# A change to a kernel

A Trainium2 kernel in raw Bass. Each change is traced through the code before it is run; then its result is given, and at the end why.

## The inputs

From the reference program:

~~~python
kernel_name = 'mk_gnn_preln_d2_gnn_r32_d6fd5d'
~~~

The reference program's inputs, by name, type and shape:

~~~text
x: float32 [256, 512]
src: int32 [4352]
dst: int32 [4352]
edge_attr_20: float32 [4352, 20]
edge_attr_4: float32 [4352, 4]
edge_weight: float32 [4352]
L0_gnn_weight: float32 [512, 512]
L0_gnn_bias: float32 [512]
L1_gnn_w_in2f_s: float32 [128, 32]
L1_gnn_w_in2f_v: float32 [128, 32]
L1_gnn_W1: float32 [20, 32]
L1_gnn_b1: float32 [32]
L1_gnn_W2: float32 [32, 192]
L1_gnn_b2: float32 [192]
L1_gnn_w_f2o1_s: float32 [64, 128]
L1_gnn_w_f2o1_v: float32 [64, 128]
L1_gnn_w_f2o2_s: float32 [128, 128]
L1_gnn_w_f2o2_v: float32 [128, 128]
~~~

## The kernel

This version passes the check below.

~~~python
import concourse.bass as bass
from concourse import mybir
from contextlib import ExitStack
def gnn_preln_kernel(nc, x, idx, dst_row, f_t, yr, w0, bias0, w1, w2, b2, w_in, w_o1s, w_o1vt, w_o2s, w_o2v,
                     iota_eye, ident_iota, out):
    fp32 = mybir.dt.float32
    fp32r = mybir.dt.float32r
    bf16 = mybir.dt.bfloat16
    i32 = mybir.dt.int32
    ALU = mybir.AluOpType
    ACT = mybir.ActivationFunctionType
    P = 128
    N, D = x.shape
    NH = N // P
    KD = D // P
    T = idx.shape[1] // 2
    E = T * P
    TG = 4
    NG = (T + TG - 1) // TG
    F = w1.shape[1] // TG
    B = w_in.shape[0]
    C = 4 * F
    S = 8
    KF = f_t.shape[0]
    RG = 3
    RW = 4
    POOL_FILTERS = (1, 2, 3)
    LATE = NG - 1
    WARM = 11
    PT = T - 4
    LN_EPS = 1e-5
    IS3 = 3.0 ** -0.5
    SB = B ** -0.5
    SF = (2 * F) ** -0.5
    def tiles(g):
        return min(TG, T - TG * g)
    ctx = ExitStack()
    with ctx:
        def sb(name, shape, dt=fp32):
            return ctx.enter_context(nc.sbuf_tensor(name, shape, dt))
        def sem(name):
            return ctx.enter_context(nc.semaphore(name))
        x_sb = sb("x_sb", [P, NH, D])
        idx_sb = sb("idx_sb", [P, 2 * T], i32)
        dst_bc = sb("dst_bc", [P, E], i32)
        f_sb = sb("f_sb", [KF, NG * P])
        yr_sb = sb("yr_sb", [P, T, 5])
        w0_sb = sb("w0_sb", [P, KD, D])
        b0_sb = sb("b0_sb", [P, D])
        w1_sb = sb("w1_sb", [KF, P])
        w2_sb = sb("w2_sb", [P, 2 * P])
        w2_hi = sb("w2_hi", [P, 2 * P], fp32r)
        w2_lo = sb("w2_lo", [P, 2 * P], fp32r)
        b2_sb = sb("b2_sb", [96, P])
        win_sb = sb("win_sb", [B, 2 * F])
        o1s_sb = sb("o1s_sb", [2 * F, B])
        o1vt_sb = sb("o1vt_sb", [B, P])
        o2s_sb = sb("o2s_sb", [B, B])
        o2v_sb = sb("o2v_sb", [B, B])
        id_iota = sb("id_iota", [P, P + NH])
        id_sb, iota_c = id_iota[:, 0:P], id_iota[:, P:P + NH]
        ie_sb = sb("ie_sb", [P, 1 + NH, N], bf16)
        iota_r, eye_sb = ie_sb[:, 0, :], ie_sb[:, 1:1 + NH, :]
        idf = sb("idf", [P, 2 * T])
        idb = sb("idb", [P, P], bf16)
        dst_b = sb("dst_b", [P, E], bf16)
        Os = sb("Os", [P, T, N], bf16)
        onehot_dst = sb("onehot_dst", [P, T * N], bf16)
        Od = onehot_dst[:, :].rearrange("p (t n) -> p t n", t=T)
        OdT = onehot_dst[:, :].rearrange("p (a e) -> p a e", a=NH)
        OsR = sb("OsR", [P, RG, TG, N], fp32r)
        st6 = sb("st6", [P, NH, 6])
        mv1 = sb("mv1", [P, NH, 2])
        h1 = sb("h1", [P, NH, D])
        h1T = sb("h1T", [P, NH, KD, P])
        xb = sb("xb", [P, NH, D])
        ve = sb("ve", [P, NH])
        neghalf = sb("neghalf", [P, 2 * NH])
        CI = sb("CI", [P, NH, N], bf16)
        A = sb("A", [P, NH, N])
        deg = sb("deg", [P, 2 * NH])
        scales = sb("scales", [P, 2 * NH])
        dinv, s1 = scales[:, 0:NH], scales[:, NH:2 * NH]
        hWs = sb("hWs", [P, NH, D])
        x1 = sb("x1", [P, NH, D])
        xsum = sb("xsum", [P, NH])
        sq = sb("sq", [P, NH])
        h2, h2T = h1, h1T
        ve2 = sb("ve2", [P, NH])
        s2 = sb("s2", [P, NH])
        Hr = sb("Hr", [P, NH, C])
        Hp = [sb(f"Hp{i}", [P, NH, C], bf16) for i in range(3)]
        za = sb("za", [P, NG * P])
        hX = sb("hX", [P, NG * P], fp32r)
        hY = sb("hY", [P, NG * P], fp32r)
        ones = sb("ones", [96, P], bf16)
        b2h = sb("b2h", [96, P], bf16)
        b2m = sb("b2m", [96, P], bf16)
        b2r = sb("b2r", [96, P])
        b2p = sb("b2p", [96, P], bf16)
        y = sb("y", [P, T, 4])
        Wsb = w0_sb
        warmup = sb("warmup", [P, 512], bf16)
        WY = sb("WY", [P, T, S * F])
        late = dst_bc[:].bitcast(fp32)
        M = late[:, 0:RG * TG * S * F].rearrange("p (o b t n) -> p o b t n", o=RG, b=2, t=TG)
        tmp = late[:, RG * TG * S * F:RG * TG * (S + 3) * F].rearrange("p (o t n) -> p o t n", o=RG, t=TG)
        Mh = sb("Mh", [P, RG, 2, TG, 4 * F], fp32r)
        Ml = sb("Ml", [P, RG, 2, TG, 4 * F], fp32r)
        aggT = sb("aggT", [P, 2, N])
        wc_sb = sb("wc_sb", [P, B])
        ta, te, te2, os1T = (za[:, i * N:(i + 1) * N] for i in range(4))
        o_sb = x_sb
        warm = sb("warm", [P, 1])
        bank = [ctx.enter_context(nc.psum_tensor(f"bank{i}", [P, 512], fp32)) for i in range(8)]
        bT = bank[2][:, :].bitcast(bf16)
        (d_x, d_idx, d_dst, d_f, d_yr, d_w0, d_b0, d_w1, d_w2, d_b2, d_win, d_o1s, d_o1v, d_o2s, d_o2v, d_id,
         d_ie, d_out) = [sem("dma_" + n) for n in
                         "x idx dst f yr w0 b0 w1 w2 b2 win o1s o1v o2s o2v id ie out".split()]
        names = ("half warmup idf idb st mv1 ve h1 tp1 h1T hW onehot onehot_p adj CI CT A degve scales hWs0 hWs1 L0 xb x1 "
                 "h2 tp2 h2T0 h2T1 sq ve2 s2 H Hp0 Hr Hp1 Hp2 z zabs zexp zln hT hhi hlo w2hi w2lo ones b2h b2r b2m b2p W Wsb y WYp WYd dstb OdT "
                 "OsR G prod part MA MB MhA MhB MlA MlB MlA_late MlB_late scat scatA aggA aggT wc wcs o1 os1 ta te tl rl os1T fin os2 ov o")
        q = {n: sem("s_" + n) for n in names.split()}
        zb = (bank[2], bank[3], bank[7])
        gbank = (bank[0], bank[1], bank[7])
        def weighted(g):
            own = [i for i in range(NG) if (i in POOL_FILTERS) == (g in POOL_FILTERS)]
            return q["WYp" if g in POOL_FILTERS else "WYd"], own.index(g) + 1
        def weight_filters(eng, wait_ge, g):
            t0, n = TG * g, tiles(g)
            w = Wsb[:, g % RW, 0:n * P].rearrange("p (t k f) -> p t k f", t=n, k=4)
            wy = WY[:, t0:t0 + n, :].rearrange("p t (k f) -> p t k f", k=S)
            yv = y[:, t0:t0 + n, 1:4].unsqueeze(3).broadcast_to((P, n, 3, F))
            y0 = y[:, t0:t0 + n, 0:1].unsqueeze(3).broadcast_to((P, n, 2, F))
            wait_ge(q["Wsb"], g + 1)
            wait_ge(q["y"], 1)
            eng.tensor_tensor(wy[:, :, 0:8:4, :], w[:, :, 0:2, :], y0, ALU.mult)
            eng.tensor_tensor(wy[:, :, 1:4, :], w[:, :, 2:3, :].broadcast_to((P, n, 3, F)), yv, ALU.mult)
            eng.tensor_tensor(wy[:, :, 5:8, :], w[:, :, 3:4, :].broadcast_to((P, n, 3, F)), yv,
                              ALU.mult).then_inc(weighted(g)[0], 1)
        block = ctx.enter_context(nc.Block())
        @block.sync
        def _(sp):
            sp.dma_start(idx_sb[:], idx).then_inc(d_idx, 16)
            sp.dma_start(w1_sb[:], w1).then_inc(d_w1, 16)
            sp.dma_start(x_sb[:, :, :], x.rearrange("(a p) d -> p a d", p=P)).then_inc(d_x, 16)
            sp.dma_start(w0_sb[:, :, :], w0.rearrange("(k p) n -> p k n", p=P)).then_inc(d_w0, 16)
            sp.dma_start(b0_sb[:], bias0.broadcast_to((P, D))).then_inc(d_b0, 16)
            sp.dma_start(win_sb[:], w_in).then_inc(d_win, 16)
            sp.dma_start(o1s_sb[:], w_o1s).then_inc(d_o1s, 16)
            sp.dma_start(dst_bc[:], dst_row.broadcast_to((P, E))).then_inc(d_dst, 16)
            sp.dma_start(o1vt_sb[:], w_o1vt).then_inc(d_o1v, 16)
            sp.dma_start(o2s_sb[:], w_o2s).then_inc(d_o2s, 16)
            sp.dma_start(o2v_sb[:], w_o2v).then_inc(d_o2v, 16)
            for a in range(NH):
                sp.wait_ge(q["ov"], a + 1)
                sp.dma_start(out[a * P:(a + 1) * P, B:], o_sb[:, a, B:]).then_inc(d_out, 16)
            sp.wait_ge(d_out, 16 * (NH + 1))
        @block.scalar
        def _(act):
            act.dma_start(ie_sb[:, :, :], iota_eye).then_inc(d_ie, 16)
            act.dma_start(f_sb[:], f_t).then_inc(d_f, 16)
            act.dma_start(id_iota[:], ident_iota).then_inc(d_id, 16)
            act.dma_start(w2_sb[:], w2).then_inc(d_w2, 16)
            act.dma_start(b2_sb[:], b2).then_inc(d_b2, 16)
            act.dma_start(yr_sb[:, :, :], yr).then_inc(d_yr, 16)
            nc.scalar.preload_act_table_set("natural_log_exp_and_others")
            def absolute(c):
                lo, hi = 512 * c, min(512 * (c + 1), NG * P)
                act.wait_ge(q["z"], c + 1)
                nc.scalar.activation(za[:, lo:hi], zb[c][:, 0:hi - lo], ACT.Abs).then_inc(q["zabs"], 1)
            absolute(0)
            for a in range(NH):
                act.wait_ge(q["tp1"], a + 1)
                nc.scalar.activation(h1T[:, a, :, :], bank[(6, 1)[a]][:, :], ACT.Copy).then_inc(q["h1T"], 1)
            absolute(1)
            absolute(2)
            act.wait_ge(q["zabs"], 3)
            nc.scalar.activation(za[:], za[:], ACT.Exp, scale=-1.0).then_inc(q["zexp"], 1)
            act.wait_ge(q["zexp"], 1)
            act.wait_ge(q["half"], 1)
            nc.scalar.activation(za[:], za[:], ACT.Ln, bias=warm[:, 0:1], scale=0.5).then_inc(q["zln"], 1)
            act.wait_ge(d_w2, 16)
            nc.scalar.activation(w2_hi[:], w2_sb[:], ACT.Copy).then_inc(q["w2hi"], 1)
            act.wait_ge(q["hT"], 3)
            nc.scalar.activation(hX[0:64, :], za[0:64, :], ACT.Copy).then_inc(q["hhi"], 1)
            nc.scalar.activation(hY[64:128, :], za[64:128, :], ACT.Copy).then_inc(q["hhi"], 1)
            act.wait_ge(d_dst, 16)
            nc.scalar.activation(dst_b[:], dst_bc[:], ACT.Copy).then_inc(q["dstb"], 1)
            def scatter_onehots(g):
                t0, n = TG * g, tiles(g)
                act.wait_ge(q["onehot"], 2 * min(t0 + n, PT))
                if t0 + n > PT:
                    act.wait_ge(q["onehot_p"], 2 * (t0 + n - PT))
                if g >= RG:
                    act.wait_ge(q["scat"], g - RG + 1)
                nc.scalar.activation(OsR[:, g % RG, 0:n, :], Os[:, t0:t0 + n, :], ACT.Copy).then_inc(q["OsR"], 1)
            for g in range(RG):
                scatter_onehots(g)
            def filters_out(g):
                act.wait_ge(q["W"], g + 1)
                if g == 0:
                    act.wait_ge(q["hW"], NH)
                if g >= RW:
                    act.wait_ge(*weighted(g - RW))
                n = tiles(g)
                nc.scalar.activation(Wsb[:, g % RW, 0:n * P], bank[3 - g % 2][:, 0:n * P], ACT.Copy).then_inc(q["Wsb"], 1)
            filters_out(0)
            act.wait_ge(q["scales"], 1)
            nc.scalar.activation(hWs[:, 0, :], bank[0][:, :], ACT.Copy, scale=s1[:, 0:1]).then_inc(q["hWs0"], 1)
            for g in range(1, 4):
                filters_out(g)
            act.wait_ge(q["h2"], 1)
            nc.scalar.activation(za[:, 0:D], h2[:, 0, :], ACT.Square, accum_out=sq[:, 0:1]).then_inc(q["sq"], 1)
            act.wait_ge(q["tp2"], 1)
            nc.scalar.activation(h2T[:, 0, :, :], bank[6][:, :], ACT.Relu).then_inc(q["h2T0"], 1)
            act.wait_ge(q["h2"], 2)
            act.wait_ge(q["sq"], 1)
            nc.scalar.activation(za[:, 0:D], h2[:, 1, :], ACT.Square, accum_out=sq[:, 1:2]).then_inc(q["sq"], 1)
            for g in range(4, 7):
                filters_out(g)
            for g in range(NG):
                n = tiles(g)
                o = g % RG
                act.wait_ge(q["MB"], g + 1)
                if g >= RG:
                    act.wait_ge(q["scat"], g - RG + 1)
                nc.scalar.activation(Mh[:, o, 1, 0:n, :], M[:, o, 1, 0:n, :], ACT.Copy).then_inc(q["MhB"], 1)
                act.wait_ge(q["MA"], g + 1)
                nc.scalar.activation(Mh[:, o, 0, 0:n, :], M[:, o, 0, 0:n, :], ACT.Copy).then_inc(q["MhA"], 1)
                if g == 1:
                    act.wait_ge(q["wc"], 1)
                    nc.scalar.activation(wc_sb[:], bank[6][:, 0:B], ACT.Copy, scale=SF * SB).then_inc(q["wcs"], 1)
                if 1 <= g and g + RG - 1 < NG:
                    scatter_onehots(g + RG - 1)
                if g in (0, 3):
                    filters_out({0: 7, 3: 8}[g])
            act.wait_ge(q["scat"], NG)
            nc.scalar.activation(aggT[:, 1, :], bank[5][:, 0:N], ACT.Copy).then_inc(q["aggT"], 1)
            act.wait_ge(q["os1"], 1)
            nc.scalar.activation(ta[:], bank[2][:, 0:N], ACT.Abs, scale=SF).then_inc(q["ta"], 1)
            act.wait_ge(q["ta"], 1)
            nc.scalar.activation(te[:], ta[:], ACT.Exp, scale=-1.0).then_inc(q["te"], 1)
            act.wait_ge(q["te"], 1)
            nc.scalar.activation(ta[:], te[:], ACT.Ln, bias=warm[:, 0:1], scale=0.5).then_inc(q["tl"], 1)
            act.wait_ge(q["o"], NH)
            act.dma_start(out.rearrange("(a p) d -> p a d", p=P)[:, :, 0:B], o_sb[:, :, 0:B]).then_inc(d_out, 16)
        @block.gpsimd
        def _(pool):
            nc.gpsimd.memset(warm[:], 0.5).then_inc(q["half"], 1)
            nc.gpsimd.memset(neghalf[:], -0.5).then_inc(q["half"], 1)
            nc.gpsimd.memset(ones[:], 1.0).then_inc(q["ones"], 1)
            pool.wait_ge(d_ie, 16)
            pool.wait_ge(q["idf"], 1)
            for t in range(PT, T):
                nc.gpsimd.tensor_scalar(Os[:, t, :], iota_r, idf[:, t:t + 1], None, ALU.is_equal).then_inc(q["onehot_p"], 1)
                nc.gpsimd.tensor_scalar(Od[:, t, :], iota_r, idf[:, T + t:T + t + 1], None,
                                        ALU.is_equal).then_inc(q["onehot_p"], 1)
            pool.wait_ge(d_b2, 16)
            nc.gpsimd.tensor_copy(b2h[:], b2_sb[:]).then_inc(q["b2h"], 1)
            pool.wait_ge(q["b2h"], 1)
            nc.gpsimd.tensor_tensor(b2r[:], b2_sb[:], b2h[:], ALU.subtract).then_inc(q["b2r"], 1)
            pool.wait_ge(q["b2r"], 1)
            nc.gpsimd.tensor_copy(b2m[:], b2r[:]).then_inc(q["b2m"], 1)
            pool.wait_ge(q["b2m"], 1)
            nc.gpsimd.tensor_copy(b2p[0:32, :], b2h[0:32, :]).then_inc(q["b2p"], 1)
            pool.wait_ge(q["b2p"], 1)
            nc.gpsimd.tensor_copy(b2p[32:64, :], b2m[32:64, :]).then_inc(q["b2p"], 1)
            pool.wait_ge(q["b2p"], 2)
            nc.gpsimd.tensor_tensor(b2p[64:96, :], b2r[64:96, :], b2m[64:96, :], ALU.subtract).then_inc(q["b2p"], 1)
            pool.wait_ge(q["b2p"], 3)
            pool.wait_ge(d_yr, 16)
            nc.gpsimd.tensor_tensor(y[:, :, :], yr_sb[:, :, 0:4], yr_sb[:, :, 4:5].broadcast_to((P, T, 4)),
                                    ALU.mult).then_inc(q["y"], 1)
            pool.wait_ge(d_b0, 16)
            pool.wait_ge(d_x, 16)
            nc.gpsimd.tensor_tensor(xb[:, :, :], x_sb[:, :, :], b0_sb[:].unsqueeze(1).broadcast_to((P, NH, D)),
                                    ALU.add).then_inc(q["xb"], 1)
            pool.wait_ge(q["degve"], 1)
            pool.wait_ge(q["half"], 2)
            nc.gpsimd.tensor_tensor(scales[:], deg[:], neghalf[:], ALU.pow).then_inc(q["scales"], 1)
            weight_filters(nc.gpsimd, pool.wait_ge, 1)
            weight_filters(nc.gpsimd, pool.wait_ge, 2)
            pool.wait_ge(q["sq"], NH)
            nc.gpsimd.tensor_scalar(ve2[:], sq[:], B / D, LN_EPS * D * D * B, ALU.mult, ALU.add).then_inc(q["ve2"], 1)
            pool.wait_ge(q["ve2"], 1)
            nc.gpsimd.tensor_tensor(s2[:], ve2[:], neghalf[:, 0:NH], ALU.pow).then_inc(q["s2"], 1)
            weight_filters(nc.gpsimd, pool.wait_ge, 3)
            for g in range(LATE):
                n = tiles(g)
                o = g % RG
                pool.wait_ge(q["MhB"], g + 1)
                if g >= RG:
                    pool.wait_ge(q["scat"], g - RG + 1)
                nc.gpsimd.tensor_tensor(Ml[:, o, 1, 0:n, :], M[:, o, 1, 0:n, :], Mh[:, o, 1, 0:n, :].bitcast(fp32),
                                        ALU.subtract).then_inc(q["MlB"], 1)
                pool.wait_ge(q["MhA"], g + 1)
                nc.gpsimd.tensor_tensor(Ml[:, o, 0, 0:n, :], M[:, o, 0, 0:n, :], Mh[:, o, 0, 0:n, :].bitcast(fp32),
                                        ALU.subtract).then_inc(q["MlA"], 1)
        @block.vector
        def _(dve):
            def onehots(t0, t1):
                for t in range(t0, t1):
                    nc.vector.tensor_scalar(Os[:, t, :], iota_r, idf[:, t:t + 1], None, ALU.is_equal).then_inc(q["onehot"], 1)
                    nc.vector.tensor_scalar(Od[:, t, :], iota_r, idf[:, T + t:T + t + 1], None,
                                            ALU.is_equal).then_inc(q["onehot"], 1)
            nc.vector.memset(warmup[:], 0.0).then_inc(q["warmup"], 1)
            dve.wait_ge(d_idx, 16)
            nc.vector.tensor_copy(idf[:], idx_sb[:]).then_inc(q["idf"], 1)
            dve.wait_ge(q["idf"], 1)
            dve.wait_ge(d_ie, 16)
            onehots(0, 6)
            dve.wait_ge(d_x, 16)
            for a in range(NH):
                nc.vector.bn_stats(st6[:, a, :], x_sb[:, a, :]).then_inc(q["st"], 1)
                dve.wait_ge(q["st"], a + 1)
                nc.vector.bn_aggr(mv1[:, a, :], st6[:, a, :]).then_inc(q["mv1"], 1)
                dve.wait_ge(q["mv1"], a + 1)
                nc.vector.tensor_scalar(h1[:, a, :], x_sb[:, a, :], mv1[:, a, 0:1], 0.0, ALU.subtract,
                                        ALU.max).then_inc(q["h1"], 1)
            nc.vector.tensor_scalar(ve[:], mv1[:, :, 1], LN_EPS, None, ALU.add).then_inc(q["ve"], 1)
            onehots(6, 16)
            dve.wait_ge(q["zln"], 1)
            for c in range(3):
                lo, hi = 512 * c, min(512 * (c + 1), NG * P)
                nc.vector.scalar_tensor_tensor(za[:, lo:hi], zb[c][:, 0:hi - lo], 0.0, za[:, lo:hi],
                                               ALU.max, ALU.add).then_inc(q["hT"], 1)
            onehots(16, PT)
            dve.wait_ge(d_id, 16)
            nc.vector.tensor_copy(idb[:], id_sb).then_inc(q["idb"], 1)
            dve.wait_ge(q["hhi"], 2)
            nc.vector.tensor_tensor(hX[64:128, :], za[0:64, :], hX[0:64, :].bitcast(fp32), ALU.subtract).then_inc(q["hlo"], 1)
            nc.vector.tensor_tensor(hY[0:64, :], za[64:128, :], hY[64:128, :].bitcast(fp32),
                                    ALU.subtract).then_inc(q["hlo"], 1)
            dve.wait_ge(q["w2hi"], 1)
            nc.vector.tensor_tensor(w2_lo[:], w2_sb[:], w2_hi[:].bitcast(fp32), ALU.subtract).then_inc(q["w2lo"], 1)
            dve.wait_ge(d_o1s, 16)
            nc.vector.tensor_scalar(o1s_sb[F:2 * F, :], o1s_sb[F:2 * F, :], IS3, None, ALU.mult).then_inc(q["o1"], 1)
            dve.wait_ge(q["adj"], 1)
            for a in range(NH):
                nc.vector.scalar_tensor_tensor(CI[:, a, :], bank[4 + a][:, 0:N], 1.0, eye_sb[:, a, :], ALU.min,
                                               ALU.add).then_inc(q["CI"], 1)
            dve.wait_ge(q["CT"], 1)
            for a in range(NH):
                dve.wait_ge(q["CI"], a + 1)
                nc.vector.scalar_tensor_tensor(A[:, a, :], bT[:, a * N:(a + 1) * N], 0.0, CI[:, a, :], ALU.add,
                                               ALU.max, accum_out=deg[:, a:a + 1]).then_inc(q["A"], 1)
            dve.wait_ge(q["A"], NH)
            dve.wait_ge(q["ve"], 1)
            nc.vector.tensor_tensor(deg[:, NH:2 * NH], deg[:, 0:NH], ve[:], ALU.mult).then_inc(q["degve"], 1)
            def node_onehots(a, c):
                lo, hi = c * E // 2, (c + 1) * E // 2
                nc.vector.tensor_scalar(OdT[:, a, lo:hi], dst_b[:, lo:hi], iota_c[:, a:a + 1], None,
                                        ALU.is_equal).then_inc(q["OdT"], 1)
            weight_filters(nc.vector, dve.wait_ge, 0)
            dve.wait_ge(q["scales"], 1)
            nc.vector.tensor_scalar(hWs[:, 1, :], bank[1][:, :], s1[:, 1:2], None, ALU.mult).then_inc(q["hWs1"], 1)
            dve.wait_ge(q["dstb"], 1)
            node_onehots(0, 0)
            node_onehots(1, 0)
            dve.wait_ge(q["xb"], 1)
            for a in range(NH):
                dve.wait_ge(q["L0"], a + 1)
                nc.vector.scalar_tensor_tensor(x1[:, a, :], bank[a][:, :], dinv[:, a:a + 1], xb[:, a, :], ALU.mult,
                                               ALU.add, accum_out=xsum[:, a:a + 1]).then_inc(q["x1"], 1)
                dve.wait_ge(q["x1"], a + 1)
                nc.vector.tensor_scalar(h2[:, a, :], x1[:, a, :], float(D), xsum[:, a:a + 1], ALU.mult,
                                        ALU.subtract).then_inc(q["h2"], 1)
            dve.wait_ge(q["tp2"], 2)
            nc.vector.tensor_scalar(h2T[:, 1, :, :], bank[7][:, :].rearrange("p (k n) -> p k n", k=KD), 0.0, None,
                                    ALU.max).then_inc(q["h2T1"], 1)
            dve.wait_ge(q["s2"], 1)
            for a in range(NH):
                dve.wait_ge(q["H"], a + 1)
                hb = bank[6 + a][:, 0:C]
                nc.vector.tensor_scalar(Hp[0][:, a, :], hb, s2[:, a:a + 1], None, ALU.mult).then_inc(q["Hp0"], 1)
                dve.wait_ge(q["Hp0"], a + 1)
                nc.vector.scalar_tensor_tensor(Hr[:, a, :], hb, s2[:, a:a + 1], Hp[0][:, a, :], ALU.mult,
                                               ALU.subtract).then_inc(q["Hr"], 1)
                dve.wait_ge(q["Hr"], a + 1)
                nc.vector.tensor_copy(Hp[1][:, a, :], Hr[:, a, :]).then_inc(q["Hp1"], 1)
                dve.wait_ge(q["Hp1"], a + 1)
                nc.vector.tensor_tensor(Hp[2][:, a, :], Hr[:, a, :], Hp[1][:, a, :], ALU.subtract).then_inc(q["Hp2"], 1)
            for g in range(NG):
                t0, n, o = TG * g, tiles(g), g % RG
                G = gbank[o][:, 0:n * C].rearrange("p (t c f) -> p t c f", t=n, c=4)
                wy = WY[:, t0:t0 + n, :].rearrange("p t (k f) -> p t k f", k=S)
                mA, mB = (M[:, o, b, 0:n, :].rearrange("p t (k f) -> p t k f", k=4) for b in range(2))
                tc = tmp[:, o, 0:n, :].rearrange("p t (c f) -> p t c f", c=3)
                dve.wait_ge(q["G"], g + 1)
                dve.wait_ge(*weighted(g))
                if g >= RG:
                    dve.wait_ge(q["MlA"], g - RG + 1)
                sn = G[:, :, 0:1, :]
                nc.vector.tensor_tensor(mB[:, :, 0:4:2, :], sn.broadcast_to((P, n, 2, F)), wy[:, :, 2:4, :], ALU.mult)
                nc.vector.tensor_tensor(mB[:, :, 1:4:2, :], G[:, :, 2:4, :], wy[:, :, 4:5, :].broadcast_to((P, n, 2, F)),
                                        ALU.mult).then_inc(q["MB"], 1)
                nc.vector.tensor_tensor(tc, G[:, :, 1:4, :], wy[:, :, 5:8, :], ALU.mult).then_inc(q["part"], 1)
                nc.vector.tensor_tensor(mA[:, :, 0:4:2, :], sn.broadcast_to((P, n, 2, F)), wy[:, :, 0:2, :], ALU.mult)
                nc.vector.tensor_tensor(mA[:, :, 3, :], G[:, :, 1, :], wy[:, :, 4, :], ALU.mult).then_inc(q["prod"], 1)
                dve.wait_ge(q["part"], g + 1)
                nc.vector.tensor_reduce(mA[:, :, 1, :], tc.rearrange("p t c f -> p t f c"), mybir.AxisListType.X,
                                        ALU.add).then_inc(q["MA"], 1)
                if g < NH:
                    node_onehots(g, 1)
                elif g + 2 < NG:
                    weight_filters(nc.vector, dve.wait_ge, g + 2)
            for b, high, low in ((0, "MhA", "MlA_late"), (1, "MhB", "MlB_late")):
                o, n = LATE % RG, tiles(LATE)
                dve.wait_ge(q[high], LATE + 1)
                nc.vector.tensor_tensor(Ml[:, o, b, 0:n, :], M[:, o, b, 0:n, :], Mh[:, o, b, 0:n, :].bitcast(fp32),
                                        ALU.subtract).then_inc(q[low], 1)
            dve.wait_ge(q["scatA"], 1)
            nc.vector.tensor_copy(aggT[:, 0, :], bank[4][:, 0:N]).then_inc(q["aggA"], 1)
            dve.wait_ge(q["ta"], 1)
            nc.vector.tensor_scalar(te2[:], bank[2][:, 0:N], SF, 0.0, ALU.mult, ALU.max).then_inc(q["rl"], 1)
            for a in range(NH):
                dve.wait_ge(q["fin"], a + 1)
                ov = o_sb[:, a, B:].rearrange("p (d c) -> p c d", c=3)
                xv = x1[:, a, B:].rearrange("p (d c) -> p c d", c=3)
                xz = bank[a][:, 0:2 * B].rearrange("p (c d) -> p c d", c=2)
                nc.vector.tensor_tensor(ov[:, 0:3:2, :], xz, xv[:, 0:3:2, :], ALU.add)
                nc.vector.tensor_tensor(ov[:, 1, :], bank[6 + a][:, 0:B], xv[:, 1, :], ALU.add).then_inc(q["ov"], 1)
                if a == 0:
                    dve.wait_ge(q["tl"], 1)
                    dve.wait_ge(q["rl"], 1)
                    nc.vector.tensor_tensor(os1T[:], te2[:], ta[:], ALU.add).then_inc(q["os1T"], 1)
            for a in range(NH):
                dve.wait_ge(q["os2"], a + 1)
                nc.vector.scalar_tensor_tensor(o_sb[:, a, 0:B], bank[2 + a][:, 0:B], SB, x1[:, a, 0:B], ALU.mult,
                                               ALU.add).then_inc(q["o"], 1)
        @block.tensor
        def _(pe):
            pe.wait_ge(q["warmup"], 1)
            for _ in range(WARM):
                nc.tensor.matmul(bank[0][:, :], warmup[:, 0:P], warmup[:], start=True, stop=True)
            pe.wait_ge(d_f, 16)
            pe.wait_ge(d_w1, 16)
            def hidden(c):
                lo, hi = 512 * c, min(512 * (c + 1), NG * P)
                nc.tensor.matmul(zb[c][:, 0:hi - lo], w1_sb[:], f_sb[:, lo:hi], start=True, stop=True).then_inc(q["z"], 1)
            hidden(0)
            hidden(1)
            pe.wait_ge(d_id, 16)
            for a in range(NH):
                pe.wait_ge(q["h1"], a + 1)
                for k in range(KD):
                    last = nc.tensor.transpose(bank[(6, 1)[a]][:, k * P:(k + 1) * P], h1[:, a, k * P:(k + 1) * P], id_sb)
                last.then_inc(q["tp1"], 1)
            hidden(2)
            pe.wait_ge(d_w0, 16)
            for a in range(NH):
                pe.wait_ge(q["h1T"], a + 1)
                for k in range(KD):
                    last = nc.tensor.matmul(bank[a][:, :], h1T[:, a, k, :], w0_sb[:, k, :], start=(k == 0), stop=(k == KD - 1))
                last.then_inc(q["hW"], 1)
            def adjacency(t0, t1):
                for t in range(t0, t1):
                    if t < PT:
                        pe.wait_ge(q["onehot"], 2 * t + 2)
                    else:
                        pe.wait_ge(q["onehot_p"], 2 * (t - PT) + 2)
                    for a in range(NH):
                        last = nc.tensor.matmul(bank[4 + a][:, 0:N], Os[:, t, a * P:(a + 1) * P], Od[:, t, :],
                                                start=(t == 0), stop=(t == T - 1))
                if t1 == T:
                    last.then_inc(q["adj"], 1)
            def filters(g):
                n = tiles(g)
                if g == 0:
                    pe.wait_ge(q["hlo"], 2)
                    pe.wait_ge(q["w2lo"], 1)
                    pe.wait_ge(q["b2p"], 3)
                    pe.wait_ge(q["ones"], 1)
                if g == 1:
                    pe.wait_ge(q["A"], NH)
                if g >= 2:
                    pe.wait_ge(q["Wsb"], g - 1)
                ps = bank[3 - g % 2][:, 0:n * P]
                nc.tensor.matmul(ps, ones[:], b2p[:].unsqueeze(1).broadcast_to((96, n, P)), start=True, stop=False)
                for i, stack in enumerate((hX, hY)[0:n // 2]):
                    for part in (w2_hi, w2_lo):
                        last = nc.tensor.matmul(ps[:, 2 * P * i:2 * P * (i + 1)], stack[:, g * P:(g + 1) * P], part[:],
                                                start=False, stop=(2 * i + 2 == n and part is w2_lo))
                last.then_inc(q["W"], 1)
            adjacency(0, T)
            filters(0)
            pe.wait_ge(q["idb"], 1)
            pe.wait_ge(q["CI"], NH)
            for a in range(NH):
                for b in range(NH):
                    last = nc.tensor.transpose(bT[:, a * N + b * P:a * N + (b + 1) * P], CI[:, b, a * P:(a + 1) * P], idb[:])
            last.then_inc(q["CT"], 1)
            filters(1)
            filters(2)
            pe.wait_ge(q["hWs0"], 1)
            pe.wait_ge(q["hWs1"], 1)
            for a in range(NH):
                for b in range(NH):
                    last = nc.tensor.matmul(bank[a][:, :], A[:, b, a * P:(a + 1) * P], hWs[:, b, :], start=(b == 0),
                                            stop=(b == NH - 1))
                last.then_inc(q["L0"], 1)
            filters(3)
            def transposes(a):
                pe.wait_ge(q["h2"], a + 1)
                for k in range(4):
                    src = h2[:, a, 0:B] if k == 0 else h2[:, a, B:].rearrange("p (b c) -> p c b", c=3)[:, k - 1, :]
                    last = nc.tensor.transpose(bank[6 + a][:, k * P:(k + 1) * P], src, id_sb)
                last.then_inc(q["tp2"], 1)
            def node_channels(a):
                pe.wait_ge(q[("h2T0", "h2T1")[a]], 1)
                for k in range(4):
                    w = win_sb[:, 0:F] if k == 0 else win_sb[:, F:2 * F]
                    last = nc.tensor.matmul(bank[6 + a][:, k * F:(k + 1) * F], h2T[:, a, k, :], w, start=True, stop=True)
                last.then_inc(q["H"], 1)
            transposes(0)
            filters(4)
            pe.wait_ge(d_win, 16)
            node_channels(0)
            transposes(1)
            filters(5)
            node_channels(1)
            filters(6)
            filters(7)
            def gather(g):
                if g == 0:
                    pe.wait_ge(q["OdT"], NH)
                    pe.wait_ge(q["Hp2"], NH)
                if (TG * g + tiles(g)) * P > E // 2:
                    pe.wait_ge(q["OdT"], 2 * NH)
                if g >= RG:
                    pe.wait_ge(q["prod"], g - RG + 1)
                for j in range(tiles(g)):
                    t = TG * g + j
                    for a in range(NH):
                        for i in range(3):
                            last = nc.tensor.matmul(gbank[g % RG][:, j * C:(j + 1) * C], OdT[:, a, t * P:(t + 1) * P],
                                                    Hp[i][:, a, :], start=(a == 0 and i == 0), stop=(a == NH - 1 and i == 2))
                last.then_inc(q["G"], 1)
            def scatter(g):
                pe.wait_ge(q["OsR"], g + 1)
                for b in (1, 0) if g < LATE else (0, 1):
                    if g < LATE:
                        pe.wait_ge(q[("MlA", "MlB")[b]], g + 1)
                    else:
                        pe.wait_ge(q[("MlA_late", "MlB_late")[b]], 1)
                    for j in range(tiles(g)):
                        t = TG * g + j
                        for part in (Mh, Ml):
                            last = nc.tensor.matmul(bank[4 + b][:, 0:N], part[:, g % RG, b, j, :], OsR[:, g % RG, j, :],
                                                    start=(t == 0 and part is Mh), stop=(t == T - 1 and part is Ml))
                    if g == LATE and b == 0:
                        last.then_inc(q["scatA"], 1)
                last.then_inc(q["scat"], 1)
            LAG = 2
            for g in range(NG + LAG):
                if g < NG:
                    gather(g)
                    if g == 3:
                        filters(8)
                if g == LAG:
                    pe.wait_ge(d_o1v, 16)
                    pe.wait_ge(d_o2v, 16)
                    nc.tensor.matmul(bank[6][:, 0:B], o1vt_sb[:], o2v_sb[:], start=True, stop=True).then_inc(q["wc"], 1)
                if g >= LAG:
                    scatter(g - LAG)
            pe.wait_ge(q["aggA"], 1)
            pe.wait_ge(q["o1"], 1)
            nc.tensor.matmul(bank[2][:, 0:N], o1s_sb[:], aggT[0:64, 0, :], start=True, stop=True).then_inc(q["os1"], 1)
            pe.wait_ge(q["aggT"], 1)
            pe.wait_ge(q["wcs"], 1)
            pe.wait_ge(d_o2s, 16)
            for a in range(NH):
                n = slice(a * P, (a + 1) * P)
                nc.tensor.matmul(bank[a][:, 0:B], aggT[64:128, 0, n], wc_sb[64:128, :], start=True, stop=True)
                nc.tensor.matmul(bank[a][:, B:2 * B], aggT[64:128, 1, n], wc_sb[64:128, :], start=True, stop=True)
                nc.tensor.matmul(bank[6 + a][:, 0:B], aggT[0:64, 1, n], wc_sb[0:64, :], start=True,
                                 stop=True).then_inc(q["fin"], 1)
            pe.wait_ge(q["os1T"], 1)
            for a in range(NH):
                n = slice(a * P, (a + 1) * P)
                nc.tensor.matmul(bank[2 + a][:, 0:B], os1T[:, n], o2s_sb[:], start=True, stop=True).then_inc(q["os2"], 1)
def kernel(x, src, dst, edge_attr_20, edge_attr_4, edge_weight, L0_gnn_weight, L0_gnn_bias, L1_gnn_w_in2f_s,
           L1_gnn_w_in2f_v, L1_gnn_W1, L1_gnn_b1, L1_gnn_W2, L1_gnn_b2, L1_gnn_w_f2o1_s, L1_gnn_w_f2o1_v,
           L1_gnn_w_f2o2_s, L1_gnn_w_f2o2_v):
    import ml_dtypes
    import numpy as np
    import concourse.bacc as bacc
    from concourse.bass_utils import run_bass_kernel_spmd
    g = {k: np.asarray(v) for k, v in locals().items() if isinstance(v, object) and hasattr(v, "shape")}
    P, TG = 128, 4
    E, R = g["edge_attr_20"].shape
    F = g["L1_gnn_W1"].shape[1]
    T = E // P
    NG = -(-T // TG)
    N = g["x"].shape[0]
    def edges_on_partitions(a):
        return np.ascontiguousarray(np.moveaxis(a.reshape(T, P, *a.shape[1:]), 0, 1))
    f = np.zeros((TG, R + 1, NG, P), np.float32)
    tiled = g["edge_attr_20"].reshape(T, P, R)
    for t in range(T):
        f[t % TG, :R, t // TG] = tiled[t].T
    f[:, R] = 1.0
    w1 = np.zeros((TG, R + 1, TG, F), np.float32)
    w2 = np.zeros((2, 2, F, 2, 4, F), np.float32)
    order = [0, 3, 2, 1]
    w2k = g["L1_gnn_W2"].reshape(F, F, 6).transpose(0, 2, 1)[:, order]
    b2k = g["L1_gnn_b2"].reshape(F, 6).T[order].reshape(-1)
    for j in range(TG):
        w1[j, :R, j] = g["L1_gnn_W1"]
        w1[j, R, j] = g["L1_gnn_b1"]
        w2[:, j % 2, :, j % 2] = w2k
    b2 = np.zeros((96, 4 * F), np.float32)
    b2[0::32] = b2k
    bf = ml_dtypes.bfloat16
    iota_eye = np.zeros((P, 1 + N // P, N), bf)
    iota_eye[:, 0] = np.arange(N)
    for a in range(N // P):
        iota_eye[:, 1 + a, a * P:(a + 1) * P] = np.eye(P, dtype=bf)
    o1v_t = np.ascontiguousarray(g["L1_gnn_w_f2o1_v"].T)
    arrays = {
        "x": g["x"],
        "idx": np.concatenate([edges_on_partitions(g["src"]), edges_on_partitions(g["dst"])], 1),
        "dst_row": g["dst"].reshape(1, E),
        "f_t": f.reshape(TG * (R + 1), NG * P),
        "yr": np.concatenate([edges_on_partitions(g["edge_attr_4"]), edges_on_partitions(g["edge_weight"])[..., None]], 2),
        "w0": g["L0_gnn_weight"],
        "bias0": g["L0_gnn_bias"].reshape(1, -1),
        "w1": w1.reshape(TG * (R + 1), TG * F),
        "w2": w2.reshape(4 * F, 8 * F),
        "b2": b2,
        "w_in": np.concatenate([g["L1_gnn_w_in2f_s"], g["L1_gnn_w_in2f_v"]], 1),
        "w_o1s": g["L1_gnn_w_f2o1_s"],
        "w_o1vt": np.concatenate([o1v_t, o1v_t], 1),
        "w_o2s": g["L1_gnn_w_f2o2_s"],
        "w_o2v": g["L1_gnn_w_f2o2_v"],
        "iota_eye": iota_eye,
        "ident_iota": np.concatenate([np.eye(P, dtype=np.float32), np.arange(N, dtype=np.float32).reshape(N // P, P).T], 1),
    }
    arrays = {k: np.ascontiguousarray(v) for k, v in arrays.items()}
    nc = bacc.Bacc("TRN2", target_bir_lowering=False, num_devices=1)
    args = [nc.dram_tensor(k, v.shape, mybir.dt.from_np(v.dtype), kind="ExternalInput").ap() for k, v in arrays.items()]
    out = nc.dram_tensor("out", g["x"].shape, mybir.dt.float32, kind="ExternalOutput").ap()
    gnn_preln_kernel(nc, *args, out)
    r = run_bass_kernel_spmd(nc, [arrays], core_ids=[0])
    return r.results[0]["out"]
~~~

## The check

Each version is built for the chip and then run in the instruction-level simulator with its race detector on. The run must end, and the outputs must be finite and agree with the reference within bounds. A version can fail by a data race, a semaphore race, a deadlock, NaN or inf, wrong values, a read of memory that it has not written, or a refusal by the build. The simulator fills memory that was never written with NaN and refuses most reads of bytes that still belong to an earlier tile. The race detector takes semaphore waits and drains, with what follows from them, as order. Queue order serves between TensorE's matmuls and transposes, except in the row-tile case below; on another engine it does not order a compute instruction's write after an earlier compute instruction's read, whatever the distance. It also counts as data races, when nothing orders them, two engines on one PSUM bank and 32-partition quadrant, reads included; two matmuls from different row tiles of one tiling mode into one bank and quadrant; and two Pool instructions in which different Q7 cores both read or both write the same 16 partitions, the cores being counted from each operand's start partition. A wait on an engine's compute instruction covers its earlier compute instructions. Most reads of SBUF or PSUM bytes last written under another tensor's name are refused, padding included.

## Change 1, to the kernel above

~~~diff
--- before.py
+++ after.py
@@ -24,10 +24,10 @@
     KF = f_t.shape[0]
     RG = 3
     RW = 4
-    POOL_FILTERS = (1, 2, 3)
+    POOL_FILTERS = (0, 2, 3, 5)
     LATE = NG - 1
     WARM = 11
-    PT = T - 4
+    PT = T - 6
     LN_EPS = 1e-5
     IS3 = 3.0 ** -0.5
     SB = B ** -0.5
@@ -77,11 +77,12 @@
         ve = sb("ve", [P, NH])
         neghalf = sb("neghalf", [P, 2 * NH])
         CI = sb("CI", [P, NH, N], bf16)
-        A = sb("A", [P, NH, N])
+        A = sb("A", [P, NH, N], fp32r)
         deg = sb("deg", [P, 2 * NH])
         scales = sb("scales", [P, 2 * NH])
         dinv, s1 = scales[:, 0:NH], scales[:, NH:2 * NH]
-        hWs = sb("hWs", [P, NH, D])
+        hW_hi = sb("hW_hi", [P, NH, D], fp32r)
+        hW_lo = sb("hW_lo", [P, NH, D], fp32r)
         x1 = sb("x1", [P, NH, D])
         xsum = sb("xsum", [P, NH])
         sq = sb("sq", [P, NH])
@@ -94,9 +95,7 @@
         hX = sb("hX", [P, NG * P], fp32r)
         hY = sb("hY", [P, NG * P], fp32r)
         ones = sb("ones", [96, P], bf16)
-        b2h = sb("b2h", [96, P], bf16)
-        b2m = sb("b2m", [96, P], bf16)
-        b2r = sb("b2r", [96, P])
+        b2r = sb("b2r", [64, P])
         b2p = sb("b2p", [96, P], bf16)
         y = sb("y", [P, T, 4])
         Wsb = w0_sb
@@ -117,8 +116,8 @@
         (d_x, d_idx, d_dst, d_f, d_yr, d_w0, d_b0, d_w1, d_w2, d_b2, d_win, d_o1s, d_o1v, d_o2s, d_o2v, d_id,
          d_ie, d_out) = [sem("dma_" + n) for n in
                          "x idx dst f yr w0 b0 w1 w2 b2 win o1s o1v o2s o2v id ie out".split()]
-        names = ("half warmup idf idb st mv1 ve h1 tp1 h1T hW onehot onehot_p adj CI CT A degve scales hWs0 hWs1 L0 xb x1 "
-                 "h2 tp2 h2T0 h2T1 sq ve2 s2 H Hp0 Hr Hp1 Hp2 z zabs zexp zln hT hhi hlo w2hi w2lo ones b2h b2r b2m b2p W Wsb y WYp WYd dstb OdT "
+        names = ("half warmup idf idb st mv1 ve h1 tp1 h1T hW onehot onehot_p adj CI CT A degve scales hW_hi hW_lo L0 xb x1 "
+                 "h2 tp2 h2T0 h2T1 sq ve2 s2 H Hp0 Hr Hp1 Hp2 z zabs zexp zln hT hhi hXlo hYlo w2hi w2lo ones b2r b2p W Wsb y WYp WYd dstb OdT "
                  "OsR G prod part MA MB MhA MhB MlA MlB MlA_late MlB_late scat scatA aggA aggT wc wcs o1 os1 ta te tl rl os1T fin os2 ov o")
         q = {n: sem("s_" + n) for n in names.split()}
         zb = (bank[2], bank[3], bank[7])
@@ -205,10 +204,11 @@
                     act.wait_ge(*weighted(g - RW))
                 n = tiles(g)
                 nc.scalar.activation(Wsb[:, g % RW, 0:n * P], bank[3 - g % 2][:, 0:n * P], ACT.Copy).then_inc(q["Wsb"], 1)
-            filters_out(0)
             act.wait_ge(q["scales"], 1)
-            nc.scalar.activation(hWs[:, 0, :], bank[0][:, :], ACT.Copy, scale=s1[:, 0:1]).then_inc(q["hWs0"], 1)
-            for g in range(1, 4):
+            for a in range(NH):
+                act.wait_ge(q["hW"], a + 1)
+                nc.scalar.activation(hW_hi[:, a, :], bank[a][:, :], ACT.Copy, scale=s1[:, a:a + 1]).then_inc(q["hW_hi"], 1)
+            for g in range(0, 2):
                 filters_out(g)
             act.wait_ge(q["h2"], 1)
             nc.scalar.activation(za[:, 0:D], h2[:, 0, :], ACT.Square, accum_out=sq[:, 0:1]).then_inc(q["sq"], 1)
@@ -217,7 +217,7 @@
             act.wait_ge(q["h2"], 2)
             act.wait_ge(q["sq"], 1)
             nc.scalar.activation(za[:, 0:D], h2[:, 1, :], ACT.Square, accum_out=sq[:, 1:2]).then_inc(q["sq"], 1)
-            for g in range(4, 7):
+            for g in range(2, 7):
                 filters_out(g)
             for g in range(NG):
                 n = tiles(g)
@@ -257,17 +257,13 @@
                 nc.gpsimd.tensor_scalar(Od[:, t, :], iota_r, idf[:, T + t:T + t + 1], None,
                                         ALU.is_equal).then_inc(q["onehot_p"], 1)
             pool.wait_ge(d_b2, 16)
-            nc.gpsimd.tensor_copy(b2h[:], b2_sb[:]).then_inc(q["b2h"], 1)
-            pool.wait_ge(q["b2h"], 1)
-            nc.gpsimd.tensor_tensor(b2r[:], b2_sb[:], b2h[:], ALU.subtract).then_inc(q["b2r"], 1)
+            nc.gpsimd.tensor_copy(b2p[:], b2_sb[:]).then_inc(q["b2p"], 1)
+            pool.wait_ge(q["b2p"], 1)
+            nc.gpsimd.tensor_tensor(b2r[:], b2_sb[0:64, :], b2p[0:64, :], ALU.subtract).then_inc(q["b2r"], 1)
             pool.wait_ge(q["b2r"], 1)
-            nc.gpsimd.tensor_copy(b2m[:], b2r[:]).then_inc(q["b2m"], 1)
-            pool.wait_ge(q["b2m"], 1)
-            nc.gpsimd.tensor_copy(b2p[0:32, :], b2h[0:32, :]).then_inc(q["b2p"], 1)
-            pool.wait_ge(q["b2p"], 1)
-            nc.gpsimd.tensor_copy(b2p[32:64, :], b2m[32:64, :]).then_inc(q["b2p"], 1)
+            nc.gpsimd.tensor_copy(b2p[0:64, :], b2r[:]).then_inc(q["b2p"], 1)
             pool.wait_ge(q["b2p"], 2)
-            nc.gpsimd.tensor_tensor(b2p[64:96, :], b2r[64:96, :], b2m[64:96, :], ALU.subtract).then_inc(q["b2p"], 1)
+            nc.gpsimd.tensor_tensor(b2p[0:32, :], b2r[0:32, :], b2p[0:32, :], ALU.subtract).then_inc(q["b2p"], 1)
             pool.wait_ge(q["b2p"], 3)
             pool.wait_ge(d_yr, 16)
             nc.gpsimd.tensor_tensor(y[:, :, :], yr_sb[:, :, 0:4], yr_sb[:, :, 4:5].broadcast_to((P, T, 4)),
@@ -276,15 +272,20 @@
             pool.wait_ge(d_x, 16)
             nc.gpsimd.tensor_tensor(xb[:, :, :], x_sb[:, :, :], b0_sb[:].unsqueeze(1).broadcast_to((P, NH, D)),
                                     ALU.add).then_inc(q["xb"], 1)
+            pool.wait_ge(q["hhi"], 2)
+            pool.wait_ge(q["xb"], 1)
+            nc.gpsimd.tensor_tensor(hY[0:64, :], za[64:128, :], hY[64:128, :].bitcast(fp32),
+                                    ALU.subtract).then_inc(q["hYlo"], 1)
+            pool.wait_ge(q["hYlo"], 1)
             pool.wait_ge(q["degve"], 1)
             pool.wait_ge(q["half"], 2)
             nc.gpsimd.tensor_tensor(scales[:], deg[:], neghalf[:], ALU.pow).then_inc(q["scales"], 1)
-            weight_filters(nc.gpsimd, pool.wait_ge, 1)
-            weight_filters(nc.gpsimd, pool.wait_ge, 2)
+            weight_filters(nc.gpsimd, pool.wait_ge, 0)
             pool.wait_ge(q["sq"], NH)
             nc.gpsimd.tensor_scalar(ve2[:], sq[:], B / D, LN_EPS * D * D * B, ALU.mult, ALU.add).then_inc(q["ve2"], 1)
             pool.wait_ge(q["ve2"], 1)
             nc.gpsimd.tensor_tensor(s2[:], ve2[:], neghalf[:, 0:NH], ALU.pow).then_inc(q["s2"], 1)
+            weight_filters(nc.gpsimd, pool.wait_ge, 2)
             weight_filters(nc.gpsimd, pool.wait_ge, 3)
             for g in range(LATE):
                 n = tiles(g)
@@ -297,6 +298,8 @@
                 pool.wait_ge(q["MhA"], g + 1)
                 nc.gpsimd.tensor_tensor(Ml[:, o, 0, 0:n, :], M[:, o, 0, 0:n, :], Mh[:, o, 0, 0:n, :].bitcast(fp32),
                                         ALU.subtract).then_inc(q["MlA"], 1)
+                if g == 1:
+                    weight_filters(nc.gpsimd, pool.wait_ge, 5)
         @block.vector
         def _(dve):
             def onehots(t0, t1):
@@ -328,10 +331,8 @@
             onehots(16, PT)
             dve.wait_ge(d_id, 16)
             nc.vector.tensor_copy(idb[:], id_sb).then_inc(q["idb"], 1)
-            dve.wait_ge(q["hhi"], 2)
-            nc.vector.tensor_tensor(hX[64:128, :], za[0:64, :], hX[0:64, :].bitcast(fp32), ALU.subtract).then_inc(q["hlo"], 1)
-            nc.vector.tensor_tensor(hY[0:64, :], za[64:128, :], hY[64:128, :].bitcast(fp32),
-                                    ALU.subtract).then_inc(q["hlo"], 1)
+            dve.wait_ge(q["hhi"], 1)
+            nc.vector.tensor_tensor(hX[64:128, :], za[0:64, :], hX[0:64, :].bitcast(fp32), ALU.subtract).then_inc(q["hXlo"], 1)
             dve.wait_ge(q["w2hi"], 1)
             nc.vector.tensor_tensor(w2_lo[:], w2_sb[:], w2_hi[:].bitcast(fp32), ALU.subtract).then_inc(q["w2lo"], 1)
             dve.wait_ge(d_o1s, 16)
@@ -352,11 +353,13 @@
                 lo, hi = c * E // 2, (c + 1) * E // 2
                 nc.vector.tensor_scalar(OdT[:, a, lo:hi], dst_b[:, lo:hi], iota_c[:, a:a + 1], None,
                                         ALU.is_equal).then_inc(q["OdT"], 1)
-            weight_filters(nc.vector, dve.wait_ge, 0)
-            dve.wait_ge(q["scales"], 1)
-            nc.vector.tensor_scalar(hWs[:, 1, :], bank[1][:, :], s1[:, 1:2], None, ALU.mult).then_inc(q["hWs1"], 1)
             dve.wait_ge(q["dstb"], 1)
             node_onehots(0, 0)
+            dve.wait_ge(q["scales"], 1)
+            for a in range(NH):
+                dve.wait_ge(q["hW_hi"], a + 1)
+                nc.vector.scalar_tensor_tensor(hW_lo[:, a, :], bank[a][:, :], s1[:, a:a + 1],
+                                               hW_hi[:, a, :].bitcast(fp32), ALU.mult, ALU.subtract).then_inc(q["hW_lo"], 1)
             node_onehots(1, 0)
             dve.wait_ge(q["xb"], 1)
             for a in range(NH):
@@ -369,16 +372,20 @@
             dve.wait_ge(q["tp2"], 2)
             nc.vector.tensor_scalar(h2T[:, 1, :, :], bank[7][:, :].rearrange("p (k n) -> p k n", k=KD), 0.0, None,
                                     ALU.max).then_inc(q["h2T1"], 1)
+            weight_filters(nc.vector, dve.wait_ge, 1)
             dve.wait_ge(q["s2"], 1)
             for a in range(NH):
                 dve.wait_ge(q["H"], a + 1)
-                hb = bank[6 + a][:, 0:C]
-                nc.vector.tensor_scalar(Hp[0][:, a, :], hb, s2[:, a:a + 1], None, ALU.mult).then_inc(q["Hp0"], 1)
+                nc.vector.tensor_scalar(Hp[0][:, a, :], bank[6 + a][:, 0:C], s2[:, a:a + 1], None,
+                                        ALU.mult).then_inc(q["Hp0"], 1)
+            for a in range(NH):
                 dve.wait_ge(q["Hp0"], a + 1)
-                nc.vector.scalar_tensor_tensor(Hr[:, a, :], hb, s2[:, a:a + 1], Hp[0][:, a, :], ALU.mult,
+                nc.vector.scalar_tensor_tensor(Hr[:, a, :], bank[6 + a][:, 0:C], s2[:, a:a + 1], Hp[0][:, a, :], ALU.mult,
                                                ALU.subtract).then_inc(q["Hr"], 1)
+            for a in range(NH):
                 dve.wait_ge(q["Hr"], a + 1)
                 nc.vector.tensor_copy(Hp[1][:, a, :], Hr[:, a, :]).then_inc(q["Hp1"], 1)
+            for a in range(NH):
                 dve.wait_ge(q["Hp1"], a + 1)
                 nc.vector.tensor_tensor(Hp[2][:, a, :], Hr[:, a, :], Hp[1][:, a, :], ALU.subtract).then_inc(q["Hp2"], 1)
             for g in range(NG):
@@ -401,10 +408,10 @@
                 dve.wait_ge(q["part"], g + 1)
                 nc.vector.tensor_reduce(mA[:, :, 1, :], tc.rearrange("p t c f -> p t f c"), mybir.AxisListType.X,
                                         ALU.add).then_inc(q["MA"], 1)
-                if g < NH:
-                    node_onehots(g, 1)
-                elif g + 2 < NG:
-                    weight_filters(nc.vector, dve.wait_ge, g + 2)
+                if 1 <= g <= NH:
+                    node_onehots(g - 1, 1)
+                if g in (0, 3, 4, 5):
+                    weight_filters(nc.vector, dve.wait_ge, {0: 4, 3: 6, 4: 7, 5: 8}[g])
             for b, high, low in ((0, "MhA", "MlA_late"), (1, "MhB", "MlB_late")):
                 o, n = LATE % RG, tiles(LATE)
                 dve.wait_ge(q[high], LATE + 1)
@@ -449,11 +456,12 @@
                 last.then_inc(q["tp1"], 1)
             hidden(2)
             pe.wait_ge(d_w0, 16)
-            for a in range(NH):
+            def first_layer(a, k0, k1):
                 pe.wait_ge(q["h1T"], a + 1)
-                for k in range(KD):
+                for k in range(k0, k1):
                     last = nc.tensor.matmul(bank[a][:, :], h1T[:, a, k, :], w0_sb[:, k, :], start=(k == 0), stop=(k == KD - 1))
-                last.then_inc(q["hW"], 1)
+                if k1 == KD:
+                    last.then_inc(q["hW"], 1)
             def adjacency(t0, t1):
                 for t in range(t0, t1):
                     if t < PT:
@@ -468,7 +476,8 @@
             def filters(g):
                 n = tiles(g)
                 if g == 0:
-                    pe.wait_ge(q["hlo"], 2)
+                    pe.wait_ge(q["hXlo"], 1)
+                    pe.wait_ge(q["hYlo"], 1)
                     pe.wait_ge(q["w2lo"], 1)
                     pe.wait_ge(q["b2p"], 3)
                     pe.wait_ge(q["ones"], 1)
@@ -483,24 +492,26 @@
                         last = nc.tensor.matmul(ps[:, 2 * P * i:2 * P * (i + 1)], stack[:, g * P:(g + 1) * P], part[:],
                                                 start=False, stop=(2 * i + 2 == n and part is w2_lo))
                 last.then_inc(q["W"], 1)
+            first_layer(0, 0, KD)
             adjacency(0, T)
-            filters(0)
+            first_layer(1, 0, 1)
             pe.wait_ge(q["idb"], 1)
             pe.wait_ge(q["CI"], NH)
             for a in range(NH):
                 for b in range(NH):
                     last = nc.tensor.transpose(bT[:, a * N + b * P:a * N + (b + 1) * P], CI[:, b, a * P:(a + 1) * P], idb[:])
             last.then_inc(q["CT"], 1)
+            first_layer(1, 1, KD)
+            filters(0)
+            for p, (part, ready) in enumerate(((hW_hi, "hW_hi"), (hW_lo, "hW_lo"))):
+                for b in range(NH):
+                    pe.wait_ge(q[ready], b + 1)
+                    for a in range(NH):
+                        last = nc.tensor.matmul(bank[a][:, :], A[:, b, a * P:(a + 1) * P], part[:, b, :],
+                                                start=(b == 0 and p == 0), stop=(b == NH - 1 and p == 1))
+                        if b == NH - 1 and p == 1:
+                            last.then_inc(q["L0"], 1)
             filters(1)
-            filters(2)
-            pe.wait_ge(q["hWs0"], 1)
-            pe.wait_ge(q["hWs1"], 1)
-            for a in range(NH):
-                for b in range(NH):
-                    last = nc.tensor.matmul(bank[a][:, :], A[:, b, a * P:(a + 1) * P], hWs[:, b, :], start=(b == 0),
-                                            stop=(b == NH - 1))
-                last.then_inc(q["L0"], 1)
-            filters(3)
             def transposes(a):
                 pe.wait_ge(q["h2"], a + 1)
                 for k in range(4):
@@ -514,14 +525,14 @@
                     last = nc.tensor.matmul(bank[6 + a][:, k * F:(k + 1) * F], h2T[:, a, k, :], w, start=True, stop=True)
                 last.then_inc(q["H"], 1)
             transposes(0)
-            filters(4)
+            filters(2)
+            transposes(1)
             pe.wait_ge(d_win, 16)
             node_channels(0)
-            transposes(1)
+            node_channels(1)
+            filters(3)
+            filters(4)
             filters(5)
-            node_channels(1)
-            filters(6)
-            filters(7)
             def gather(g):
                 if g == 0:
                     pe.wait_ge(q["OdT"], NH)
@@ -556,8 +567,8 @@
             for g in range(NG + LAG):
                 if g < NG:
                     gather(g)
-                    if g == 3:
-                        filters(8)
+                    if g in (0, 1, 4):
+                        filters({0: 6, 1: 7, 4: 8}[g])
                 if g == LAG:
                     pe.wait_ge(d_o1v, 16)
                     pe.wait_ge(d_o2v, 16)
~~~

### Trace

1. Hunks in order.
- Constants: `POOL_FILTERS` becomes (0, 2, 3, 5) and `PT = T - 6`.
- Buffers: `A` becomes fp32r. `hWs` is replaced by `hW_hi` and `hW_lo`, both fp32r [P, 2, 512]. `b2h` and `b2m` go, and `b2r` is 64 rows.
- Semaphores: hWs0, hWs1, hlo, b2h and b2m go. hW_hi, hW_lo, hXlo and hYlo arrive.
- ScalarE: `hW_hi` for both halves reads bank[0] and bank[1] before `filters_out(0)`. The filters_out calls are regrouped.
- Pool: b2p is built in place, `hY[0:64]` moves here, and weight filters run 0, 2, 3, 5.
- VectorE: `hW_lo` reads bank[a], the Hp loops are split by stage, and weight filters run 1, 4, 6, 7, 8. The second-half `node_onehots` move to g=1, 2.
- TensorE: `first_layer` is split around the adjacency and CT, L0 becomes a two-part product, and the filters calls move.

2. Sizes. w1 fills [KF, P], so F=32, C=128, B=128; D=512, N=256, NH=2, KD=4. NG=9 with even tile counts gives T=34 or 36. The slice `(hX, hY)[0:n // 2]` points to T=34, E=4352, which also covers the 4224 words of M and tmp in dst_bc.

3. Does SBUF still fit? At T=34, bytes per partition:
- dst_bc 17408, Os 17408, onehot_dst 17408, WY 34816, dst_b 8704: 95744.
- OsR, Mh, Ml: 36864, running 132608.
- za, hX, hY, f_sb: 18432, running 151040.
- w0 8192, and x, h1, h1T, xb, x1 at 4096 each: 28672, running 179712.
- hW_hi and hW_lo 8192, A 2048, aggT 2048, b0 2048: running 194048.
- w1 512, w2 with its hi and lo 3072, b2 512, win 256, four o-weights 2048, id_iota 520, ie 1536, idb 256, CI 1024, Hr 1024, Hp 1536, ones, b2r and b2p 1024, warmup 1024, wc 512: 14856, running 208904.
- idx and idf 544, yr 680, y 544, small ones about 160: about 210830.

The Trainium skill (SBUF page) gives about 208 KiB usable, 212992 bytes. It fits by roughly 2 KB. T=36 would add 5736, but the printed code does not settle T by itself; the slice favours 34.

4. b2p in place: do the three parts come out? The copy puts the high part in all 96 rows. `b2r` is b2 minus high on rows 0:64. The next copy puts the middle part in rows 0:64, and `b2p[0:32] = b2r - b2p` leaves the low part. Rows 0, 32 and 64 hold low, middle and high, with waits b2p 1, b2r 1 and b2p 2 between them. The sum is unchanged.

5. `hY[0:64]` on Pool. Inputs start at partition 64 and the output at 0, so core k reads one set of partitions and writes another. Neighbours: `pool.wait_ge(q["xb"], 1)` before and `pool.wait_ge(q["hYlo"], 1)` after separate it from other Pool work. hhi 2 covers hY[64:128]. VectorE's `hXlo` needs only the first ScalarE copy, and hhi 1 is that one.

6. Is za overwritten too soon by Square? Square waits h2, which follows L0 and scales, and scales is issued after the hYlo wait. That order closes it.

7. Do w0_sb and Wsb still avoid each other? `filters_out(0)` keeps `act.wait_ge(q["hW"], NH)`, and hW 2 comes with the last k of `first_layer(1, 1, KD)`. Bank[1] stays in one accumulation group over k=0, then 1..3; CT in between writes bank[2], another bank.

8. Deadlock over the new order. ScalarE waits scales, then hW, then W 1, then W 2. TensorE issues filters(1) after L0, which needs hW_lo, and VectorE gives that after hW_hi 2 without needing W. Middle: VectorE's weight_filters(1) needs Wsb 2, given before ScalarE waits h2. filters(6) follows gather(0), which needs Hp2 and OdT 2. Late: filters(8) after gather(4) needs prod 2, OdT 4 and Wsb 7. filters_out(8) waits weighted(4), the second WYd, issued after VectorE's g=0. Pool filter 5 needs Wsb 6. Pool order 0, 2, 3, 5 and Vector order 1, 4, 6, 7, 8 match `own.index`. No cycle appears.

9. One-hots: PT=28, Pool makes 28..33, and both consumers count from PT. ScalarE's scatter_onehots count with `min(t0 + n, PT)`. Second-half OdT at g=1, 2 closes no cycle, since gathers 0 to 3 reach only tile 15, below 17.

10. The new L0 loop. TensorE:
`pe.wait_ge(q[ready], b + 1)` then for a in 0, 1 `matmul(bank[a][:, :], ..., start=(b == 0 and p == 0), ...)`.
First trip p=0, b=0: the wait is hW_hi >= 1, then a=0 writes bank[0] and a=1 writes bank[1], both with start. Who still reads those banks?
- ScalarE `hW_hi[:, 1, :]` reads bank[1], and it signals hW_hi 2, not 1.
- VectorE `hW_lo[:, 0, :]` reads bank[0] after its own `dve.wait_ge(q["hW_hi"], 1)`, and `hW_lo[:, 1, :]` reads bank[1] after hW_hi 2.

11. Could an earlier TensorE wait order these reads? Before the loop come `first_layer(1, 1, KD)` (h1T) and filters(0) (hXlo, hYlo, w2lo, b2p, ones). All are raised before scales is awaited or without reference to hW_lo. The first hW_lo wait is at p=1, b=0, after all four p=0 matmuls. So nothing orders the p=0 write of bank[0] after VectorE's read of it, nor the write of bank[1] after ScalarE's.

12. Consequence. The same hW_hi 1 releases both the start matmul into bank[0] and VectorE's read of bank[0], all 128 partitions. The PSUM page says two engines on one bank and quadrant collide, and the value also changes: hW_lo would take A·hW_hi in place of hW. The remaining L0 waits do not undo it.

13. Remaining places. A as fp32r holds small integers, exact; both L0 operands are fp32r. The split Hp loops wait each stage per a. They hold.

14. Weighing: the L0 write over banks 0 and 1 is unordered against the hW_lo and second hW_hi reads on every schedule. Wrong values would follow, but the race is met first. The space total is the lesser doubt. The forecast is a data race on PSUM bank 0 or 1.

Verdict before the run: it fails with a data race (chance of passing: 3 in 100).

### Result

The version failed with a data race.

~~~text
PsumBankConflict: PSUM bank conflict (core 0): PE WRITE(bank0) and the earlier DVE READ(bank0) both use PSUM bank 0, partitions 0-31, and nothing orders them: the earlier instruction is DVE instruction #79 and engine PE is only synchronized with DVE instructions through #77.
Prior Instruction I-418 : DVE TensorScalarPtr wait:S[s_hW_hi]>=1 out=[dt.float32r@hW_lo_set:[[1024, 128], [1, 512]]] in=[dt.float32@bank0_set:[[512, 128], [1, 512]], dt.float32@scales_set+2:[[4, 128], [1, 1]], dt.float32@hW_hi_set:[[1024, 128], [1, 512]]] op0=AluOpType.mult reverse0=False op1=AluOpType.subtract reverse1=False apply_transpose=False is_tensor_scalar_addr=False is_scalar_tensor_tensor=True is_tensor_tensor_scan=False negate_second_output=False  update:S[s_hW_lo]++1
Current Instruction I-746 :  PE Matmult wait:S[s_hW_hi]>=1 out=[dt.float32@bank0_set:[[512, 128], [1, 512]]] in=[dt.float32r@hW_hi_set:[[1024, 128], [1, 512]], dt.float32r@A_set:[[512, 128], [1, 128]]] start_tensor_calc=True stop_tensor_calc=False tile_size=(128, 128) tile_position=(0, 0) 
~~~

## Trying a fix

Steps 10 to 12 found this: PE I-746, the start `Matmult`, and DVE I-418, instruction #79, meet on bank0 behind `s_hW_hi`>=1. A repair that keeps the product in banks 0 and 1 must hold both start writes until `hW_lo` reaches NH; that also covers ScalarE's bank 1 read.

~~~diff
--- before.py
+++ after.py
@@ -504,4 +504,5 @@
             first_layer(1, 1, KD)
             filters(0)
+            pe.wait_ge(q["hW_lo"], NH)
             for p, (part, ready) in enumerate(((hW_hi, "hW_hi"), (hW_lo, "hW_lo"))):
                 for b in range(NH):
~~~

The second `hW_lo` increment follows both VectorE reads and, through `hW_hi` 2, both ScalarE reads, so no start matmul can meet them. The new wait closes no cycle: `hW_lo` needs `dstb`, `scales` and `hW_hi`, none of which needs L0 or the filter output. No buffer grows. What remains is a second fault that the early stop hid, perhaps in the moved filters or the Pool steps; their waits appear sound. Chance of passing: 88 in 100.

The patched version passed the check.

The run confirms that the added wait orders the product behind the reads, and that no second fault hid behind the first in the simulator; the patched version was not run on a chip. The patch cures the fault. It gives up overlap of the high pass with the making of `hW_lo`, and holds bank 0 a little longer than needed: a count of a + 1 before each bank's start matmul would also serve, so the "must" written before the run was too strict for bank 0.

## Why change 1 failed

The deciding rule is the PSUM page's: accesses by two engines to one bank and quadrant need an order. Here the wait on `hW_hi` 1 did not order the start writes behind the reads that make `hW_lo` and the second half of `hW_hi`. Before the change TensorE waited for `hWs0` and `hWs1`, which the readers of banks 0 and 1 raised themselves.

A chip could be harmed: where the accesses overlap in time, the page reports PSUM_COLLISION with wrong reads, and a matmul landing first would make `hW_lo` use a product instead of hW.

The trace in hindsight. The forecast was right, and steps 10 and 11 decided it.
Step 12's "hW_lo would take A·hW_hi" is one outcome among several: a read between the high matmuls would see only the b=0 partial product, while a read after all four would see the whole one, since none of them waits for VectorE.
Step 14 is right that the order is missing on every schedule, but it overstates in "Wrong values would follow": values go wrong only if the write overtakes the read or collides with it.
Step 2 left T between 34 and 36, and step 3's space total rested on that choice. The build produced a program, so the space doubt is closed. The pass of the patched version closes the deadlock doubt of step 8 for the simulator. The trace named no separate second fault; its bank[1] pair is cured by the same wait.

To carry over. When a value is split into high and low parts and the product of the parts is written back to the PSUM banks of the source, check that the first matmul into each bank is ordered after every other engine's last read of that bank in the quadrants it writes, not only after the part it consumes is ready.
